# A change to a kernel

A Trainium2 kernel in Tile. Each change is traced through the code before it is run; then its result is given, and at the end why.

## The inputs

From the reference program:

~~~python
kernel_name = 'mk_gps_d1_gnn_r16_367c94'
~~~

The reference program's inputs, by name, type and shape:

~~~text
x: float32 [6250, 256]
src: int32 [100000]
dst: int32 [100000]
edge_weight: float32 [100000]
L0_gnn_W: float32 [256, 256]
L0_gnn_b: float32 [256]
L0_gnn_gamma: float32 [256]
L0_gnn_beta: float32 [256]
L0_mix_Wq: float32 [256, 256]
L0_mix_Wkv: float32 [512, 256]
L0_mix_Wproj: float32 [256, 256]
L0_mix_bproj: float32 [256]
L0_ffn_gate_w: float32 [256, 16]
L0_ffn_gate_b: float32 [16]
L0_ffn_w1: float32 [16, 256, 512]
L0_ffn_b1: float32 [16, 512]
L0_ffn_w2: float32 [16, 512, 256]
L0_ffn_b2: float32 [16, 256]
L0_ffn_gamma: float32 [256]
L0_ffn_beta: float32 [256]
~~~

## The kernel

This version passes the check below. Parts that the changes do not touch are left out, as marked.

~~~python
import heapq
from contextlib import ExitStack
import concourse.bass as bass
import concourse.tile as tile
from concourse import mybir
from concourse._compat import with_exitstack
from concourse.bass import IndirectOffsetOnAxis
from concourse.masks import make_identity
F32 = mybir.dt.float32
BF = mybir.dt.bfloat16
I32 = mybir.dt.int32
I16 = mybir.dt.int16
AF = mybir.ActivationFunctionType
OP = mybir.AluOpType
AX = mybir.AxisListType
P = 128
N = 6250
D = 256
NT = (N + P - 1) // P
NFULL = N // P
GRP = 4
NG = (NT + GRP - 1) // GRP
HEAD = 32
EPS = 1e-5
E_ALL = 100000
EP = 125
EC = E_ALL // EP
BLK = 256
NB = (E_ALL + NT * (BLK - 1)) // BLK
NCOL = NB * BLK // P
DEGC = 8
NE = 16
F = 512
FJ = F // P
KB = (2 * N + NE * (BLK - 1)) // BLK
WROW = 2 * F + FJ * D + FJ + D
def rows(t):
    return min(P, N - t * P)
def bucket(nc, pool, psum, key, n_buckets, n_blocks, pos, blk_of, ones, before):
    v = nc.vector
    p, n = key.shape
    cnt = pool.tile([p, n_buckets], F32, name="cnt")
    one_b = pool.tile([p, n], BF, name="one_b")
    v.memset(one_b, 1.0)
    v.memset(pos, 1.0)
    for t in range(n_buckets):
        hit = pool.tile([p, n], BF, name="hit", bufs=3)
        v.tensor_scalar(hit, key, float(t), None, op0=OP.is_equal, op1=OP.add,
                        accum_out=cnt[:, t:t + 1])
    tot = psum.tile([p, 64], F32, name="tot")
    nc.tensor.matmul(tot[:, :n_buckets], ones[:p, :p], cnt, start=True, stop=True)
    pre = psum.tile([p, 64], F32, name="pre")
    nc.tensor.matmul(pre[:, :n_buckets], before[:p, :p], cnt, start=True, stop=True)
    nblk_i = pool.tile([p, n_buckets], I32, name="nblk_i")
    v.tensor_scalar(nblk_i, tot[:, :n_buckets], float(BLK - 1), None, op0=OP.add)
    v.tensor_scalar(nblk_i, nblk_i, 8, None, op0=OP.logical_shift_right)
    nblk = pool.tile([p, n_buckets], F32, name="nblk")
    v.tensor_copy(nblk, nblk_i)
    first = pool.tile([p, n_buckets], F32, name="first")
    v.tensor_tensor_scan(first, ones[:p, :n_buckets], nblk, 0.0, op0=OP.mult, op1=OP.add)
    v.tensor_sub(first, first, nblk)
    base = pool.tile([p, n_buckets], F32, name="base")
    v.scalar_tensor_tensor(base, first, float(BLK), pre[:, :n_buckets], op0=OP.mult, op1=OP.add)
    for t in range(n_buckets):
        hit = pool.tile([p, n], BF, name="hit", bufs=3)
        v.tensor_scalar(hit, key, float(t), None, op0=OP.is_equal)
        run = pool.tile([p, n], F32, name="run", bufs=2)
        v.tensor_tensor_scan(run, one_b, hit, base[:, t:t + 1], op0=OP.mult, op1=OP.add)
        v.copy_predicated(pos, hit.bitcast(I16), run)
    iota_b = pool.tile([p, n_blocks], F32, name="iota_b")
    nc.gpsimd.iota(iota_b, pattern=[[1, n_blocks]], base=0, channel_multiplier=0,
                   allow_small_or_imprecise_dtypes=True)
    v.memset(blk_of, 0.0)
    for t in range(1, n_buckets):
        v.scalar_tensor_tensor(blk_of, iota_b, first[:, t:t + 1], blk_of, op0=OP.is_ge, op1=OP.add)
CPR = 8
EW = CPR * P
ER = (E_ALL + EW - 1) // EW
NCH = (E_ALL + P - 1) // P
NCA = ER * CPR
PADC = E_ALL - (ER - 1) * EW
NWIN = NCH // CPR + 2
HI = P // 16
HB = 168
LAG = 6
def group_of(c):
    return (c + CPR // 2) // CPR
def load_rows(eng, t, a):
    n = (ER - 2) * EW
    eng.dma_start(t[:ER - 2, :], a[:n].rearrange("(p c) -> p c", p=ER - 2))
    eng.dma_start(t[ER - 2:ER - 1, :], a[n:n + EW].rearrange("(p c) -> p c", p=1))
    eng.dma_start(t[ER - 1:ER, :PADC], a[n + EW:].rearrange("(p c) -> p c", p=1))
class Weave:
    def __init__(self):
        self.steps, self.count = [], 0
    def add(self, at, piece):
        heapq.heappush(self.steps, (at, self.count, piece))
        self.count += 1
    def run(self, slot):
        while self.steps and self.steps[0][0] <= slot:
            at, n, piece = heapq.heappop(self.steps)
            wait = next(piece, None)
            if wait is not None:
                heapq.heappush(self.steps, (slot + wait, n, piece))
@with_exitstack
def gps_layer(ctx: ExitStack, tc: tile.TileContext, x, src, dst, ew, **rest):
    nc = tc.nc
    v = nc.vector
    top = ctx.enter_context(tc.tile_pool(name="top", bufs=1))
    X = top.tile([P, NT, D], F32, name="X")
    rows3 = top.tile([P, 3, EW], F32, name="rows3")
    loc_e, src_e, ew_e = rows3[:ER, 0, :], rows3[:ER, 1, :].bitcast(I32), rows3[:ER, 2, :]
    flag = top.tile([1, 1], I32, name="flag")
    with tc.tile_pool(name="chk", bufs=1) as cp, \
            tc.tile_pool(name="chk_ps", bufs=1, space=bass.MemoryType.PSUM) as cps:
        dst_e = cp.tile([ER, EW], I32, name="dst_e")
        v.memset(dst_e[:, PADC:], N - 50)
        v.memset(ew_e[:, PADC:], 0.0)
        v.memset(src_e[:, PADC:], 0)
        load_rows(nc.sync, dst_e, dst)
        load_rows(nc.scalar, ew_e, ew)
        load_rows(nc.scalar, src_e, src)
        for t0 in range(0, NFULL, 8):
            nc.sync.dma_start(X[:, t0:t0 + 8, :],
                              x[t0 * P:(t0 + 8) * P, :].rearrange("(t p) c -> p t c", p=P))
        nc.sync.dma_start(X[:rows(NFULL), NFULL, :], x[NFULL * P:, :])
        lo = cp.tile([ER, CPR], F32, name="lo")
        nc.gpsimd.iota(lo, pattern=[[P // 2, 2], [0, CPR // 2]], base=-(P // 2), channel_multiplier=P // 2,
                       allow_small_or_imprecise_dtypes=True)
        v.tensor_tensor(loc_e.rearrange("p (j e) -> p j e", j=CPR),
                        dst_e.rearrange("p (j e) -> p j e", j=CPR),
                        lo[:, :, None].to_broadcast([ER, CPR, P]), op=OP.subtract)
        ends = cp.tile([ER, 2], F32, name="ends")
        v.tensor_reduce(ends[:, 0:1], loc_e, axis=AX.X, op=OP.max)
        v.tensor_reduce(ends[:, 1:2], loc_e, axis=AX.X, op=OP.min)
        outside = cp.tile([ER, 2], F32, name="outside")
        v.tensor_scalar(outside[:, 0:1], ends[:, 0:1], float(P), None, op0=OP.is_ge)
        v.tensor_scalar(outside[:, 1:2], ends[:, 1:2], 0.0, None, op0=OP.is_lt)
        one = cp.tile([ER, 1], F32, name="one")
        v.memset(one, 1.0)
        n_out = cps.tile([1, 2], F32, name="n_out")
        nc.tensor.matmul(n_out, one, outside, start=True, stop=True)
        tot = cp.tile([1, 1], F32, name="tot")
        v.tensor_reduce(tot, n_out, axis=AX.X, op=OP.add)
        v.tensor_scalar(flag, tot, 0.0, None, op0=OP.is_equal)
    ok = nc.values_load(flag[0:1, 0:1], min_val=0, max_val=1,
                        skip_runtime_bounds_check_because="a comparison's result")
    with tc.If(ok) as cmp:
        with tc.manual_schedule(engines={mybir.EngineType.PE, mybir.EngineType.DVE, mybir.EngineType.Activation,
                                         mybir.EngineType.SP}):
            windowed_layer(tc, X, rows3, **rest)
    with cmp.Else():
        general_layer(tc, X, src, dst, ew, **rest)
@with_exitstack
def windowed_layer(ctx: ExitStack, tc: tile.TileContext, X, rows3, W, b, gamma, beta, wqT, wkvT, wprojT, bproj,
                   gate_w, gate_b, experts, f_gamma, f_beta, out):
    nc = tc.nc
    v = nc.vector
    act = nc.scalar.activation
    loc_e, src_e, ew_e = rows3[:ER, 0, :], rows3[:ER, 1, :].bitcast(I32), rows3[:ER, 2, :]
    def bcast(ap, n):
        return bass.AP(tensor=ap.tensor, offset=ap.offset, ap=[[0, P], [1, n]])
    keep = ctx.enter_context(tc.tile_pool(name="w_keep", bufs=1))
    dram = ctx.enter_context(tc.tile_pool(name="w_dram", bufs=1, space=bass.MemoryType.DRAM))
    hs = dram.tile([N, D], F32, name="w_hs")
    xslots = dram.tile([KB * BLK, D], F32, name="w_xslots")
    yslots = dram.tile([KB * BLK, D], F32, name="w_yslots")
    def one(shape, name, dt=F32):
        return keep.tile(shape, dt, name=name)
    ident = one([P, P], "ident")
    make_identity(nc, ident)
    iota_row = one([P, P], "iota_row")
    nc.gpsimd.iota(iota_row, pattern=[[1, P]], base=0, channel_multiplier=0,
                   allow_small_or_imprecise_dtypes=True)
    iota_g = one([P, 2, P], "iota_g")
    nc.gpsimd.iota(iota_g[:, 0, :], pattern=[[-P // 2, 2], [1, P // 2]], base=P // 2, channel_multiplier=0,
                   allow_small_or_imprecise_dtypes=True)
    nc.gpsimd.iota(iota_g[:, 1, :], pattern=[[1, P]], base=0, channel_multiplier=0,
                   allow_small_or_imprecise_dtypes=True)
    iota_p = one([P, 1], "iota_p")
    nc.gpsimd.iota(iota_p, pattern=[[0, 1]], base=0, channel_multiplier=1,
                   allow_small_or_imprecise_dtypes=True)
    zero_b = one([P, 512], "zero_b", BF)
    v.memset(zero_b, 0.0)
    ones = one([P, P], "ones")
    v.memset(ones, 1.0)
    eps_t = one([P, 1], "eps_t")
    v.memset(eps_t, EPS)
    dinv = one([P, NT], "dinv")
    rsd = one([P, NT], "rsd")
    nmr = one([P, NT], "nmr")
    mv1 = one([P, NT, 2], "mv1")
    v.memset(mv1, 1.0)
    rs1 = one([P, NT], "rs1")
    nm1 = one([P, NT], "nm1")
    mv2 = one([P, NT, 2], "mv2")
    v.memset(mv2, 1.0)
    rs2 = one([P, NT], "rs2")
    nm2 = one([P, NT], "nm2")
    logits = one([P, NT, NE], "logits")
    w12 = one([P, NT, 2], "w12")
    slot_i = one([P, NT, 2], "slot_i", I32)
    wrow_i = one([P, KB], "wrow_i", I32)
    last = one([P, 2, D], "last")
    loc_t = one([P, NCA], "loc_t")
    w_t = one([P, NCA], "w_t")
    src_t = one([P, NCA], "src_t", I32)
    def stats(pool, mv, src_tile):
        r = src_tile.shape[0]
        st = pool.tile([P, 6], F32, name="bnst", bufs=4)
        v.bn_stats(st[:r], src_tile)
        v.bn_aggr(mv, st[:r])
    def inv_std(pool, rs, var):
        sd = pool.tile([P, rs.shape[1]], F32, name="sd", bufs=2)
        p = rs.shape[0]
        act(sd[:p], var, AF.Sqrt, bias=eps_t[:p], scale=1.0)
        v.reciprocal(rs, sd[:p])
    def minus_mean(nm, mv, rs):
        v.scalar_tensor_tensor(nm, mv[:, :, 0], -1.0, rs, op0=OP.mult, op1=OP.mult)
    with tc.tile_pool(name="deg", bufs=1) as sp, \
            tc.tile_pool(name="deg_ps", bufs=1, space=bass.MemoryType.PSUM) as sps:
        loc_i = sp.tile([P, NCA], I16, name="loc_i")
        def columns(rows_e, outs):
            for h in range(2):
                tp = sps.tile([P, CPR // 2, ER], F32, name="tpe", bufs=2)
                for j in range(CPR // 2):
                    c0 = (h * CPR // 2 + j) * P
                    nc.tensor.transpose(tp[:, j, :], rows_e[:, c0:c0 + P], ident[:ER, :ER])
                for o, copy in outs:
                    copy(o.rearrange("e (p j) -> e j p", j=CPR)[:, h * CPR // 2:(h + 1) * CPR // 2, :], tp)
        columns(loc_e, [(loc_i, v.tensor_copy), (loc_t, nc.scalar.copy)])
        columns(ew_e, [(w_t, nc.scalar.copy)])
        lo_i = sp.tile([P, NCA], I16, name="lo_i")
        hi_i = sp.tile([P, NCA], I16, name="hi_i")
        v.tensor_scalar(lo_i, loc_i, 15, None, op0=OP.bitwise_and)
        v.tensor_scalar(hi_i, loc_i, 4, None, op0=OP.logical_shift_right)
        lo_b = sp.tile([P, NCA], BF, name="lo_b")
        hi_b = sp.tile([P, NCA], BF, name="hi_b")
        v.tensor_copy(lo_b, lo_i)
        v.tensor_copy(hi_b, hi_i)
        w3 = sp.tile([P, 3, NCA], BF, name="w3")
        left = sp.tile([P, NCA], F32, name="left")
        v.tensor_copy(w3[:, 0, :], w_t)
        v.tensor_sub(left, w_t, w3[:, 0, :])
        v.tensor_copy(w3[:, 1, :], left)
        v.tensor_sub(left, left, w3[:, 1, :])
        v.tensor_copy(w3[:, 2, :], left)
        deg = sps.tile([16, 3, 512], F32, name="deg")
        for i in range(3):
            nc.tensor.matmul(deg[:, i, :3 * HB], zero_b[:, :16], zero_b[:, :3 * HB], start=True, stop=False)
        C = NCA // 2
        for c0 in range(0, NCA, C):
            lo1 = sp.tile([P, 16, C], BF, name="lo1", bufs=2)
            for i in range(16):
                v.tensor_scalar(lo1[:, i, :], lo_b[:, c0:c0 + C], float(i), None, op0=OP.is_equal)
            hw = sp.tile([P, HI, 3, C], BF, name="hw", bufs=2)
            for i in range(HI):
                for s in range(3):
                    v.scalar_tensor_tensor(hw[:, i, s, :], hi_b[:, c0:c0 + C], float(i), w3[:, s, c0:c0 + C],
                                           op0=OP.is_equal, op1=OP.mult)
            for c in range(c0, min(c0 + C, NCH)):
                g0 = 4 * group_of(c)
                h0 = g0
                while h0 < g0 + HI:
                    i = h0 // HB
                    h1 = min(g0 + HI, (i + 1) * HB)
                    nc.tensor.matmul(deg[:, i, (h0 - i * HB) * 3:(h1 - i * HB) * 3], lo1[:, :, c - c0],
                                     hw[:, h0 - g0:h1 - g0, :, c - c0].rearrange("p h s -> p (h s)"),
                                     start=False, stop=False)
                    h0 = h1
            if c0 == 0:
                sf = sp.tile([ER, EW], F32, name="sf")
                nc.scalar.copy(sf, src_e)
                columns(sf, [(src_t, nc.scalar.copy)])
        for i in range(3):
            nc.tensor.matmul(deg[:, i, :3 * HB], zero_b[:, :16], zero_b[:, :3 * HB], start=False, stop=True)
        for t in range(NT):
            stats(sp, mv1[:rows(t), t, :], X[:rows(t), t, :])
        inv_std(sp, rs1, mv1[:, :, 1])
        minus_mean(nm1, mv1, rs1)
        spread = sp.tile([16, 8, P], F32, name="spread")
        v.memset(spread, 0.0)
        for a in range(8):
            v.tensor_copy(spread[:, a, a * 16:(a + 1) * 16], ident[:16, :16])
        deg16 = sp.tile([16, 3, HB], F32, name="deg16")
        for i in range(3):
            v.tensor_reduce(deg16[:, i, :], deg[:, i, :3 * HB].rearrange("p (h s) -> p h s", s=3),
                            axis=AX.X, op=OP.add)
        dps = sps.tile([P, NT], F32, name="dps")
        d8 = deg16.rearrange("p i h -> p (i h)")[:, 4:4 + 8 * NT].rearrange("p (t a) -> p t a", a=8)
        for a in range(8):
            nc.tensor.matmul(dps, spread[:, a, :], d8[:, :, a], start=(a == 0), stop=(a == 7))
        sdeg = sp.tile([P, NT], F32, name="sdeg")
        act(sdeg, dps, AF.Sqrt, bias=ones[:, 0:1], scale=1.0)
        v.reciprocal(dinv, sdeg)
        v.tensor_mul(rsd, rs1, dinv)
        minus_mean(nmr, mv1, rsd)
    msg = ctx.enter_context(ExitStack())
    sums = msg.enter_context(tc.tile_pool(name="w_sums", bufs=1))
    AGG = sums.tile([P, NT, D], F32, name="AGG")
    TG = 7
    for t0 in range(0, NT, TG):
        for t in range(t0, t0 + TG):
            r = rows(t)
            if t % 5 < 2:
                act(AGG[:r, t, :], X[:r, t, :], AF.Identity, bias=nmr[:r, t:t + 1], scale=rsd[:r, t:t + 1])
            else:
                v.tensor_scalar(AGG[:r, t, :], X[:r, t, :], mv1[:r, t, 0:1], rsd[:r, t:t + 1],
                                op0=OP.subtract, op1=OP.mult)
        n = min(NFULL, t0 + TG) - t0
        nc.sync.dma_start(hs[t0 * P:(t0 + n) * P, :].rearrange("(t p) c -> p t c", p=P), AGG[:, t0:t0 + n, :])
        if n < TG:
            nc.sync.dma_start(hs[NFULL * P:, :], AGG[:rows(NFULL), NFULL, :])
    wp = msg.enter_context(tc.tile_pool(name="w_wts", bufs=1))
    def weight(ap, n, name):
        w = wp.tile([P, 2, n], F32, name=name)
        nc.scalar.dma_start(w, ap.rearrange("(k p) n -> p k n", p=P))
        return w
    wkv_sb = weight(wkvT, 2 * D, "wkv_sb")
    wq_sb = weight(wqT, D, "wq_sb")
    w_sb = weight(W, D, "w_sb")
    wproj_sb = weight(wprojT, D, "wproj_sb")
    gw = weight(gate_w, NE, "gw")
    par = wp.tile([P, 4, D], F32, name="par")
    for i, a in enumerate((b, gamma, beta, bproj)):
        nc.scalar.dma_start(par[:, i, :], bcast(a, D))
    gb = wp.tile([P, NE], F32, name="gb")
    nc.scalar.dma_start(gb, bcast(gate_b, NE))
    nc.scalar.dma_start(last[:, 0, :], bcast(f_gamma, D))
    nc.scalar.dma_start(last[:, 1, :], bcast(f_beta, D))
    mp = msg.enter_context(tc.tile_pool(name="w_msg", bufs=4))
    aps = msg.enter_context(tc.tile_pool(name="acc_ps", bufs=2, space=bass.MemoryType.PSUM))
    ps = msg.enter_context(tc.tile_pool(name="mix_ps", bufs=6, space=bass.MemoryType.PSUM))
    def bank(name):
        return ps.tile([P, 512], F32, name=name, tag="bank")
    def transposes(dst_ps, src_tile):
        r = src_tile.shape[0]
        for k in range(2):
            nc.tensor.transpose(dst_ps[:, k, :r], src_tile[:, k * P:(k + 1) * P], ident[:r, :r])
    v.tensor_scalar(par[:, 1:3, :], par[:, 1:3, :], 0.5, None, op0=OP.mult)
    heads = wp.tile([P, P], F32, name="heads")
    v.memset(heads, 0.0)
    for h in range(P // HEAD):
        v.memset(heads[h * HEAD:(h + 1) * HEAD, h * HEAD:(h + 1) * HEAD], 1.0)
    zero = wp.tile([P, 2 * D], F32, name="zero")
    v.memset(zero, 0.0)
    zero = zero[:, None, :].to_broadcast([P, 4, 2 * D])
    XA = 4
    xa = []
    for i in range(XA):
        xa.append(wp.tile([P, D + 1], F32, name=f"xa{i}"))
        v.memset(xa[i][:, D:], 1.0)
    M = wp.tile([P, 2, D], F32, name="M")
    ksum = wp.tile([P, D], F32, name="ksum")
    kx = []
    def attend(t):
        r = rows(t)
        xn = xa[t % XA]
        act(xn[:r, :D], X[:r, t, :], AF.Identity, bias=nm1[:r, t:t + 1], scale=rs1[:r, t:t + 1])
        yield 1
        tp = bank("tp").rearrange("p (k c) -> p k c", k=4)
        transposes(tp, xn[:r, :D])
        xnT = mp.tile([P, 2, P], F32, name="xnT", bufs=3)
        nc.scalar.copy(xnT[:, :, :r], tp[:, :2, :r])
        yield 2
        kp = bank("kp")
        for k in range(2):
            nc.tensor.matmul(kp[:r, :D], xnT[:, k, :r], wkv_sb[:, k, :D], start=(k == 0), stop=(k == 1))
        e = mp.tile([P, D], F32, name="e", bufs=3)
        v.tensor_scalar(e[:r], kp[:r, :D], 0.0, None, op0=OP.min)
        act(e[:r], e[:r], AF.Exp)
        yield 2
        kf = mp.tile([P, D], F32, name="kf", bufs=3)
        v.scalar_tensor_tensor(kf[:r], kp[:r, :D], 0.0, e[:r], op0=OP.max, op1=OP.add)
        yield 2
        if t == 0:
            kx.extend((bank("kx0"), bank("kx1")))
        for j in range(2):
            nc.tensor.matmul(kx[j][:, :D + 1], kf[:r, j * P:(j + 1) * P], xn[:r], start=(t == 0), stop=(t == NT - 1))
    def context():
        kxs = wp.tile([P, 2, D + 1], F32, name="kxs")
        for j in range(2):
            v.tensor_copy(kxs[:, j, :], kx[j][:, :D + 1])
        yield 2
        kxT = wp.tile([P, 2, D], F32, name="kxT")
        for j in range(2):
            tp = bank("tp").rearrange("p (k c) -> p k c", k=4)
            transposes(tp, kxs[:, j, :D])
            nc.scalar.copy(kxT[:, :, j * P:(j + 1) * P], tp[:, :2, :])
        diag = wp.tile([P, 2, P], F32, name="diag")
        for j in range(2):
            v.tensor_scalar(diag[:, j, :], ident, kxs[:, j, D:D + 1], None, op0=OP.mult)
        yield 3
        kp = bank("kp")
        for j in range(2):
            nc.tensor.matmul(kp[:, j * P:(j + 1) * P], ones, diag[:, j, :], start=True, stop=True)
        v.tensor_copy(ksum, kp[:, :D])
        cT = bank("cT")
        for j in range(2):
            for k in range(2):
                nc.tensor.matmul(cT[:, j * P:(j + 1) * P], wkv_sb[:, k, D + j * P:D + (j + 1) * P],
                                 kxT[:, k, j * P:(j + 1) * P], start=(k == 0), stop=(k == 1))
        cbd = wp.tile([P, 2, P], F32, name="cbd")
# ... lines 404 to 410 left out
    def residual(ts_):
        n = len(ts_)
        R = [rows(t) for t in ts_]
        mv = mp.tile([P, n, 2], F32, name="mv", bufs=2)
        rs = mp.tile([P, n], F32, name="rs", bufs=2)
        v.memset(mv, 1.0)
        xn, xgT, qh, e, q, h, qT = [], [], [], [], [], [], []
        for i, t in enumerate(ts_):
            r = R[i]
            xn.append(mp.tile([P, D], F32, name="xn", bufs=4))
            act(xn[i][:r], X[:r, t, :], AF.Identity, bias=nm1[:r, t:t + 1], scale=rs1[:r, t:t + 1])
            yield 1
        for i, t in enumerate(ts_):
# ... lines 424 to 427 left out
            xgT.append(mp.tile([P, 4, P], F32, name="xgT", bufs=4))
            nc.scalar.copy(xgT[i][:, :, :r], tp[:, :, :r])
            yield 1
        for i, t in enumerate(ts_):
# ... lines 432 to 437 left out
            e.append(mp.tile([P, D], F32, name="e", bufs=3))
            v.tensor_scalar(e[i][:r], qh[i][:r, :D], 0.0, None, op0=OP.min)
            act(e[i][:r], e[i][:r], AF.Exp)
            h.append(mp.tile([P, D], F32, name="h", bufs=4))
# ... lines 442 to 445 left out
            q.append(mp.tile([P, D], F32, name="q", bufs=3))
            v.scalar_tensor_tensor(q[i][:r], qh[i][:r, :D], 0.0, e[i][:r], op0=OP.max, op1=OP.add)
            qk = mp.tile([P, D], F32, name="qk", bufs=2)
            v.tensor_mul(qk[:r], q[i][:r], ksum[:r])
            den = mp.tile([P, 8], F32, name="den", bufs=2)
# ... lines 451 to 458 left out
            qT.append(mp.tile([P, 2, P], F32, name="qT", bufs=4))
# ... lines 460 to 481 left out
        for i, t in enumerate(ts_):
            r = R[i]
            y = mp.tile([P, D], F32, name="y2", bufs=2)
# ... lines 485 to 487 left out
            yT = mp.tile([P, 2, P], F32, name="yT", bufs=2)
# ... lines 489 to 491 left out
            for k in range(2):
                nc.tensor.matmul(gl[:r, :NE], yT[:, k, :r], gw[:, k, :], start=(k == 0), stop=(k == 1))
            v.tensor_add(logits[:r, t, :], gl[:r, :NE], gb[:r])
    weave = Weave()
    pitch = 3.5
# ... lines 497 to 507 left out
    NROW = 3 * EW // D
    hrows, hots, accs = {}, {}, {}
    slot = 0
    while slot < NCH + LAG or weave.steps:
        c = slot
        if c < NCH:
# ... lines 514 to 517 left out
            hots[c] = mp.tile([P, P], F32, name="hot", bufs=LAG + 4)
# ... lines 519 to 521 left out
        if 0 <= c < NCH:
# ... lines 523 to 525 left out
            if first:
                accs[g] = aps.tile([P, D], F32, name="acc")
# ... lines 528 to 542 left out
    before = one([P, P], "before")
    v.tensor_scalar(before, iota_row, iota_p, None, op0=OP.is_gt)
    with tc.tile_pool(name="w_gate", bufs=1) as gp, \
            tc.tile_pool(name="w_gate_ps", bufs=1, space=bass.MemoryType.PSUM) as gps:
        full = [P, NT, NE]
        ie = iota_row[:, None, :NE].to_broadcast(full)
        key = gp.tile([P, NT, 2], F32, name="key")
        top = gp.tile([P, NT, 2], F32, name="top")
        hit = gp.tile(full, F32, name="top_hit")
        for k in range(2):
            v.tensor_reduce(top[:, :, k], logits, axis=AX.X, op=OP.max)
            v.tensor_tensor(hit, logits, top[:, :, k:k + 1].to_broadcast(full), op=OP.is_lt)
            v.scalar_tensor_tensor(hit, hit, float(NE), ie, op0=OP.mult, op1=OP.add)
            v.tensor_reduce(key[:, :, k], hit, axis=AX.X, op=OP.min)
            if k == 0:
                v.tensor_tensor(hit, ie, key[:, :, 0:1].to_broadcast(full), op=OP.is_equal)
                v.scalar_tensor_tensor(logits, hit, -3.0e38, logits, op0=OP.mult, op1=OP.add)
        v.tensor_sub(w12[:, :, 1], top[:, :, 1], top[:, :, 0])
        ex = gp.tile([P, NT], F32, name="ex")
        act(ex, w12[:, :, 1], AF.Exp)
        tok = gp.tile([P, NT], F32, name="tok")
        nc.gpsimd.iota(tok, pattern=[[P, NT]], base=0, channel_multiplier=1,
                       allow_small_or_imprecise_dtypes=True)
        v.tensor_scalar(tok, tok, float(N), 64.0, op0=OP.is_ge, op1=OP.mult)
        keyb = gp.tile([P, 2 * NT], BF, name="keyb")
        v.tensor_tensor(keyb.rearrange("p (t k) -> p t k", k=2), key,
                        tok[:, :, None].to_broadcast([P, NT, 2]), op=OP.add)
        pos = gp.tile([P, 2 * NT], F32, name="kpos")
        blk_of = gp.tile([P, KB], F32, name="kblk")
# ... lines 572 to 574 left out
        for t in range(NT):
            r = rows(t)
            y = gp.tile([P, D], F32, name="y3", bufs=8)
# ... lines 578 to 585 left out
        den = gp.tile([P, NT], F32, name="den2")
# ... lines 587 to 589 left out
    with tc.tile_pool(name="w_ffn", bufs=2) as fp, \
            tc.tile_pool(name="w_ffn_ps", bufs=2, space=bass.MemoryType.PSUM) as ps:
        offs, wts, xss, xTs = [], {}, {}, {}
        def fetch(k):
            if k % 8 == 0:
                _, offs[:] = nc.values_load_multi_w_load_instructions(
                    wrow_i[0:1, k:k + 8], engines=[mybir.EngineType.SP], min_val=0,
                    max_val=(NE - 1) * P,
                    skip_runtime_bounds_check_because="a block's expert is 0 to NE - 1 by its count")
            wts[k] = fp.tile([P, WROW], F32, name="wt", bufs=4)
            nc.sync.dma_start(wts[k], experts[bass.ds(offs[k % 8], P), :])
            xss[k] = fp.tile([P, 2, D], F32, name="xs", bufs=4)
            nc.sync.dma_start(xss[k], xslots[k * BLK:(k + 1) * BLK, :].rearrange("(u p) c -> p u c", p=P))
        def turn(k):
            xs = xss.pop(k)
            tp = ps.tile([P, 2, BLK], F32, name="tp")
            for u in range(2):
                for c in range(2):
                    nc.tensor.transpose(tp[:, c, u * P:(u + 1) * P], xs[:, u, c * P:(c + 1) * P], ident)
            xTs[k] = fp.tile([P, 2, BLK], F32, name="xT")
            v.tensor_copy(xTs[k], tp)
# ... lines 611 to 613 left out
        for k in range(KB):
# ... lines 615 to 621 left out
            hT = fp.tile([P, FJ, BLK], F32, name="hT")
            for j in range(FJ):
                hp = ps.tile([P, BLK], F32, name="hp", bufs=3)
# ... lines 625 to 630 left out
            y = fp.tile([P, 2, D], F32, name="y")
            for u in range(2):
                yp = ps.tile([P, D], F32, name="yp")
# ... lines 634 to 638 left out
    with tc.tile_pool(name="w_fin", bufs=3) as fp:
        RG = 7
        parts, ys = {}, {}
        def collect(t):
            r = rows(t)
            for k in range(2):
                parts[t, k] = fp.tile([P, D], F32, name="part", bufs=16)
                nc.gpsimd.indirect_dma_start(
                    out=parts[t, k][:r], out_offset=None, in_=yslots,
                    in_offset=IndirectOffsetOnAxis(ap=slot_i[:r, t, k:k + 1], axis=0))
        for t in range(7):
            collect(t)
        for t0 in range(0, NT, RG):
            mv = fp.tile([P, RG, 2], F32, name="mv", bufs=2)
            rs = fp.tile([P, RG], F32, name="rs", bufs=2)
            v.memset(mv, 1.0)
            for t in range(t0, t0 + RG):
                r = rows(t)
                y = ys[t] = fp.tile([P, D], F32, name="y4", bufs=2 * RG)
# ... lines 658 to 667 left out
            for t in range(t0, t0 + RG):
# ... lines 669 to 671 left out
                o = fp.tile([P, D], F32, name="o", bufs=4)
# ... lines 673 to 675 left out
def general_layer(ctx: ExitStack, tc: tile.TileContext, X, src, dst, ew, W, b, gamma, beta, wqT, wkvT,
# ... lines 677 to 679 left out
    def bcast(ap, n):
        return bass.AP(tensor=ap.tensor, offset=ap.offset, ap=[[0, P], [1, n]])
    keep = ctx.enter_context(tc.tile_pool(name="keep", bufs=1))
    dram = ctx.enter_context(tc.tile_pool(name="dram", bufs=1, space=bass.MemoryType.DRAM))
    hs = dram.tile([N, D], F32, name="hs")
    slots = dram.tile([P * NCOL, 3], I32, name="slots")
    xslots = dram.tile([KB * BLK, D], F32, name="xslots")
    yslots = dram.tile([KB * BLK, D], F32, name="yslots")
    ident = keep.tile([P, P], F32, name="ident")
    make_identity(nc, ident)
    iota_row = keep.tile([P, P], F32, name="iota_row")
    nc.gpsimd.iota(iota_row, pattern=[[1, P]], base=0, channel_multiplier=0,
                   allow_small_or_imprecise_dtypes=True)
    iota_p = keep.tile([P, 1], F32, name="iota_p")
    nc.gpsimd.iota(iota_p, pattern=[[0, 1]], base=0, channel_multiplier=1,
                   allow_small_or_imprecise_dtypes=True)
    ones = keep.tile([P, P], F32, name="ones")
    v.memset(ones, 1.0)
    before = keep.tile([P, P], F32, name="before")
    v.tensor_scalar(before, iota_row, iota_p, None, op0=OP.is_gt)
    eps_t = keep.tile([P, 1], F32, name="eps_t")
    v.memset(eps_t, EPS)
    heads = keep.tile([P, P], F32, name="heads")
# ... lines 703 to 705 left out
    dinv = keep.tile([P, NT], F32, name="dinv")
    tile_off = keep.tile([P, NB], I32, name="tile_off")
    mv1 = keep.tile([P, NT, 2], F32, name="mv1")
    v.memset(mv1, 1.0)
    rs1 = keep.tile([P, NT], F32, name="rs1")
    logits = keep.tile([P, NT, NE], F32, name="logits")
    v.memset(logits, 0.0)
    w12 = keep.tile([P, NT, 2], F32, name="w12")
    slot_i = keep.tile([P, NT, 2], I32, name="slot_i")
    wrow_i = keep.tile([P, KB], I32, name="wrow_i")
    last = keep.tile([P, 2, D], F32, name="last")
    AGG = keep.tile([P, NT, D], F32, name="AGG")
    v.memset(AGG[:, NFULL, :], 0.0)
    def stats(pool, mv, src_tile):
        r = src_tile.shape[0]
        st = pool.tile([P, 6], F32, name="bnst", bufs=4)
        v.bn_stats(st[:r], src_tile)
        v.bn_aggr(mv, st[:r])
    def inv_std(pool, rs, var):
        sd = pool.tile([P, rs.shape[1]], F32, name="sd", bufs=2)
        p = rs.shape[0]
        nc.scalar.activation(sd[:p], var, AF.Sqrt, bias=eps_t[:p], scale=1.0)
        v.reciprocal(rs, sd[:p])
    def normalise(dst_tile, src_tile, mv, rs):
        v.tensor_scalar(dst_tile, src_tile, mv[:, 0:1], rs, op0=OP.subtract, op1=OP.mult)
    edge = ctx.enter_context(ExitStack())
    epool = edge.enter_context(tc.tile_pool(name="edge", bufs=1, side="right"))
    pack = epool.tile([EP, EC, 3], I32, name="pack")
    packf = pack.bitcast(F32)
    addr = epool.tile([EP, EC], I32, name="addr")
    with tc.tile_pool(name="sort", bufs=1) as sp, \
            tc.tile_pool(name="sort_ps", bufs=1, space=bass.MemoryType.PSUM) as sps:
        dst_i = sp.tile([EP, EC], I32, name="dst_i")
        src_i = sp.tile([EP, EC], I32, name="src_i")
        ew_t = sp.tile([EP, EC], F32, name="ew_t")
# ... lines 741 to 743 left out
        empty = sp.tile([P, NCOL * 3], I32, name="empty")
# ... lines 745 to 751 left out
        tid_i = sp.tile([EP, EC], I32, name="tid_i")
        v.tensor_scalar(tid_i, dst_i, 7, None, op0=OP.logical_shift_right)
        tid = sp.tile([EP, EC], BF, name="tid")
        v.tensor_copy(tid, tid_i)
        loc_i = sp.tile([EP, EC], I32, name="loc_i")
# ... lines 757 to 760 left out
        pos = sp.tile([EP, EC], F32, name="pos")
        blk_of = sp.tile([EP, NB], F32, name="blk_of")
        bucket(nc, sp, sps, tid, NT, NB, pos, blk_of, ones, before)
        v.tensor_scalar(tile_off[:EP], blk_of, float(D), None, op0=OP.mult)
        pos_i = sp.tile([EP, EC], I32, name="pos_i")
# ... lines 766 to 776 left out
        deg = sps.tile([P, 64], F32, name="deg")
        for c0 in range(0, EC, DEGC):
            loc = sp.tile([EP, DEGC, P], F32, name="loc", bufs=2)
            v.tensor_tensor(loc, packf[:, c0:c0 + DEGC, 1:2].to_broadcast([EP, DEGC, P]),
                            iota_row[:EP, None, :].to_broadcast([EP, DEGC, P]), op=OP.is_equal)
            wt = sp.tile([EP, DEGC, NT], F32, name="wt", bufs=2)
# ... lines 783 to 789 left out
        sdeg = sp.tile([P, NT], F32, name="sdeg")
# ... lines 791 to 796 left out
    apool = attn.enter_context(tc.tile_pool(name="attn", bufs=1))
    qT = apool.tile([P, 2, N], F32, name="qT")
    with tc.tile_pool(name="proj", bufs=2) as wp, \
            tc.tile_pool(name="proj_ps", bufs=2, space=bass.MemoryType.PSUM) as ps, \
            tc.tile_pool(name="ctx_ps", bufs=1, space=bass.MemoryType.PSUM) as cps:
        def weight(ap, n, name):
            w = wp.tile([P, 2, n], F32, name=name, bufs=1)
            nc.scalar.dma_start(w, ap.rearrange("(k p) n -> p k n", p=P))
            return w
# ... lines 806 to 809 left out
        for i in range(2):
            va = wp.tile([P, 2, P + 1], F32, name=f"vaug{i}", bufs=1)
            v.memset(va[:, :, P:], 1.0)
            vaug.append(va)
        ctx_ps = [cps.tile([P, 512], F32, name=f"ctx{j}") for j in range(2)]
        def elu1(dst_tile, src_ps, shape, name):
            r, n = src_ps.shape
            e = wp.tile(shape, F32, name=name, bufs=1)
            v.tensor_scalar(e[:r, :n], src_ps, 0.0, None, op0=OP.min)
            nc.scalar.activation(e[:r, :n], e[:r, :n], AF.Exp)
            v.scalar_tensor_tensor(dst_tile, src_ps, 0.0, e[:r, :n], op0=OP.max, op1=OP.add)
        for g in range(NG):
            t0, t1 = g * GRP, min(NT, (g + 1) * GRP)
            n = min(N, t1 * P) - t0 * P
            xnT = wp.tile([P, 2, GRP * P], F32, name="xnT", bufs=1)
            for t in range(t0, t1):
                r, o = rows(t), (t - t0) * P
                xn = wp.tile([P, D], F32, name="xn", bufs=3)
                normalise(xn[:r], X[:r, t, :], mv1[:r, t, :], rs1[:r, t:t + 1])
                tp = ps.tile([P, 2, P], F32, name="tp")
# ... lines 830 to 832 left out
                kv = ps.tile([P, 2 * D], F32, name="kv")
# ... lines 834 to 838 left out
                kf = wp.tile([P, D], F32, name="kf")
                elu1(kf[:r], kv[:r, :D], [P, D], "ke")
                hp = ps.tile([P, 512], F32, name="qh")
# ... lines 842 to 848 left out
            for j in range(2):
                qp = ps.tile([P, 512], F32, name="qh")
# ... lines 851 to 860 left out
        ctx_bd = wp.tile([P, 2, P], F32, name="ctx_bd", bufs=1)
        sum_bd = wp.tile([P, 2, P], F32, name="sum_bd", bufs=1)
# ... lines 863 to 865 left out
        for g in range(NG):
            n0, n1 = g * 512, min(N, (g + 1) * 512)
            n = n1 - n0
            for j in range(2):
                num = ps.tile([P, 512], F32, name="kv")
                nc.tensor.matmul(num[:, :n], ctx_bd[:, j, :], qT[:, j, n0:n1], start=True, stop=True)
                den = ps.tile([P, 512], F32, name="qh")
                nc.tensor.matmul(den[:, :n], sum_bd[:, j, :], qT[:, j, n0:n1], start=True, stop=True)
                inv = wp.tile([P, 512], F32, name="qe", bufs=1)
# ... lines 875 to 878 left out
    with tc.tile_pool(name="msg", bufs=4) as mp, \
            tc.tile_pool(name="msg_ps", bufs=4, space=bass.MemoryType.PSUM) as ps:
        es = mp.tile([P, NCOL, 3], I32, name="es", bufs=1)
# ... lines 882 to 885 left out
        for k in range(NB):
# ... lines 887 to 892 left out
            part = ps.tile([P, D], F32, name="part")
            for u in range(2):
                c = 2 * k + u
                hrow = mp.tile([P, D], F32, name="hrow", bufs=8)
# ... lines 897 to 899 left out
                hot = mp.tile([P, P], F32, name="hot")
# ... lines 901 to 905 left out
    with tc.tile_pool(name="res", bufs=3) as ep, \
            tc.tile_pool(name="res_ps", bufs=2, space=bass.MemoryType.PSUM) as ps:
        par = ep.tile([P, 4, D], F32, name="par", bufs=1)
        for i, a in enumerate((b, gamma, beta, bproj)):
            nc.scalar.dma_start(par[:, i, :], bcast(a, D))
        gb = ep.tile([P, NE], F32, name="gb", bufs=1)
        nc.scalar.dma_start(gb, bcast(gate_b, NE))
        wproj_sb = ep.tile([P, 2, D], F32, name="wproj_sb", bufs=1)
        nc.scalar.dma_start(wproj_sb, wprojT.rearrange("(k p) n -> p k n", p=P))
        gw = ep.tile([P, 2, NE], F32, name="gw", bufs=1)
        nc.scalar.dma_start(gw, gate_w.rearrange("(k p) n -> p k n", p=P))
        RG = 7
        for t0 in range(0, NT, RG):
            ts_ = range(t0, t0 + RG)
            mv = ep.tile([P, RG, 2], F32, name="mv", bufs=2)
            rs = ep.tile([P, RG], F32, name="rs", bufs=2)
# ... lines 922 to 929 left out
            mv2 = ep.tile([P, RG, 2], F32, name="mv2", bufs=2)
            rs2 = ep.tile([P, RG], F32, name="rs2", bufs=2)
            v.memset(mv2, 1.0)
            for t in ts_:
# ... lines 934 to 938 left out
                xn = ep.tile([P, D], F32, name="xn")
# ... lines 940 to 942 left out
                mix = ps.tile([P, D], F32, name="mix")
# ... lines 944 to 946 left out
                m = ep.tile([P, D], F32, name="m")
# ... lines 948 to 953 left out
            for t in ts_:
                r, i = rows(t), t - t0
                normalise(AGG[:r, t, :], X[:r, t, :], mv2[:r, i, :], rs2[:r, i:i + 1])
                tp = ps.tile([P, 2, P], F32, name="tp")
                for k in range(2):
                    nc.tensor.transpose(tp[:, k, :r], AGG[:r, t, k * P:(k + 1) * P], ident[:r, :r])
                yT = ep.tile([P, 2, P], F32, name="yT")
                nc.scalar.copy(yT[:, :, :r], tp[:, :, :r])
                gl = ps.tile([P, NE], F32, name="gl")
                for k in range(2):
                    nc.tensor.matmul(gl[:r], yT[:, k, :r], gw[:, k, :], start=(k == 0), stop=(k == 1))
                v.tensor_add(logits[:r, t, :], gl[:r], gb[:r])
    attn.close()
    with tc.tile_pool(name="gate", bufs=1) as gp, \
            tc.tile_pool(name="gate_ps", bufs=1, space=bass.MemoryType.PSUM) as gps:
        full = [P, NT, NE]
        ie = iota_row[:, None, :NE].to_broadcast(full)
        key = gp.tile([P, NT, 2], F32, name="key")
        top = gp.tile([P, NT, 2], F32, name="top")
        hit = gp.tile(full, F32, name="top_hit")
        for k in range(2):
            v.tensor_reduce(top[:, :, k], logits, axis=AX.X, op=OP.max)
            v.tensor_tensor(hit, logits, top[:, :, k:k + 1].to_broadcast(full), op=OP.is_lt)
            v.scalar_tensor_tensor(hit, hit, float(NE), ie, op0=OP.mult, op1=OP.add)
            v.tensor_reduce(key[:, :, k], hit, axis=AX.X, op=OP.min)
            if k == 0:
                v.tensor_tensor(hit, ie, key[:, :, 0:1].to_broadcast(full), op=OP.is_equal)
                v.scalar_tensor_tensor(logits, hit, -3.0e38, logits, op0=OP.mult, op1=OP.add)
        v.tensor_sub(w12[:, :, 1], top[:, :, 1], top[:, :, 0])
        ex = gp.tile([P, NT], F32, name="ex")
        nc.scalar.activation(ex, w12[:, :, 1], AF.Exp)
        den = gp.tile([P, NT], F32, name="den")
# ... lines 986 to 988 left out
        tok = gp.tile([P, NT], F32, name="tok")
        nc.gpsimd.iota(tok, pattern=[[P, NT]], base=0, channel_multiplier=1,
                       allow_small_or_imprecise_dtypes=True)
        v.tensor_scalar(tok, tok, float(N), 64.0, op0=OP.is_ge, op1=OP.mult)
        keyb = gp.tile([P, 2 * NT], BF, name="keyb")
        v.tensor_tensor(keyb.rearrange("p (t k) -> p t k", k=2), key,
                        tok[:, :, None].to_broadcast([P, NT, 2]), op=OP.add)
        pos = gp.tile([P, 2 * NT], F32, name="kpos")
        blk_of = gp.tile([P, KB], F32, name="kblk")
# ... lines 998 to 1008 left out
    with tc.tile_pool(name="ffn", bufs=2) as fp, \
            tc.tile_pool(name="ffn_ps", bufs=2, space=bass.MemoryType.PSUM) as ps:
        for k in range(KB):
            wt = fp.tile([P, WROW], F32, name="wt", bufs=3)
# ... lines 1013 to 1019 left out
            xs = fp.tile([P, 2, D], F32, name="xs", bufs=3)
            nc.sync.dma_start(xs, xslots[k * BLK:(k + 1) * BLK, :].rearrange("(u p) c -> p u c", p=P))
            tp = ps.tile([P, 2, BLK], F32, name="tp")
# ... lines 1023 to 1025 left out
            xT = fp.tile([P, 2, BLK], F32, name="xT")
            v.tensor_copy(xT, tp)
            hT = fp.tile([P, FJ, BLK], F32, name="hT")
            for j in range(FJ):
                hp = ps.tile([P, BLK], F32, name="hp")
# ... lines 1031 to 1034 left out
            y = fp.tile([P, 2, D], F32, name="y")
            for u in range(2):
                yp = ps.tile([P, D], F32, name="yp")
# ... lines 1038 to 1042 left out
    with tc.tile_pool(name="fin", bufs=3) as fp:
        RG = 7
        for t0 in range(0, NT, RG):
            mv = fp.tile([P, RG, 2], F32, name="mv", bufs=2)
            rs = fp.tile([P, RG], F32, name="rs", bufs=2)
            v.memset(mv, 1.0)
            for t in range(t0, t0 + RG):
                r = rows(t)
                y = AGG[:r, t, :]
                for k in range(2):
                    part = fp.tile([P, D], F32, name="part", bufs=6)
# ... lines 1054 to 1059 left out
            for t in range(t0, t0 + RG):
# ... lines 1061 to 1065 left out
                o = fp.tile([P, D], F32, name="o")
                v.tensor_add(o[:r], y, X[:r, t, :])
                nc.sync.dma_start(out[t * P:t * P + r, :], o[:r])
def kernel(**inputs):
# ... lines 1070 to 1090 left out
    for name, val in given.items():
        val = np.ascontiguousarray(val)
        arrays[f"in_{name}"] = val
        args[name] = nc.dram_tensor(f"in_{name}", val.shape, mybir.dt.from_np(val.dtype),
                                    kind="ExternalInput").ap()
    args["out"] = nc.dram_tensor("out_dram", (N, D), F32, kind="ExternalOutput").ap()
# ... lines 1097 to 1101 left out
~~~

## The check

Each version is built for the chip and then run in the instruction-level simulator with its race detector on. The run must end, and the outputs must be finite and agree with the reference within bounds. A version can fail by a data race, a semaphore race, a deadlock, NaN or inf, wrong values, a read of memory that it has not written, or a refusal by the build. The simulator fills memory that was never written with NaN and refuses most reads of bytes that still belong to an earlier tile. Tile gives a tile its slot at its first write; tiles of one tag take their slots in the order in which the code first writes them, while other ready work may be reordered; a deadlock over slots is found when the kernel is built. The race detector takes semaphore waits and drains, with what follows from them, as order. Queue order serves between TensorE's matmuls and transposes, except in the row-tile case below; on another engine it does not order a compute instruction's write after an earlier compute instruction's read, whatever the distance. It also counts as data races, when nothing orders them, two engines on one PSUM bank and 32-partition quadrant, reads included; two matmuls from different row tiles of one tiling mode into one bank and quadrant; and two Pool instructions in which different Q7 cores both read or both write the same 16 partitions, the cores being counted from each operand's start partition. A wait on an engine's compute instruction covers its earlier compute instructions. Most reads of SBUF or PSUM bytes last written under another tensor's name are refused, padding included.

## Change 1, to the kernel above

~~~diff
--- before.py
+++ after.py
@@ -114,7 +114,7 @@
     with tc.tile_pool(name="chk", bufs=1) as cp, \
             tc.tile_pool(name="chk_ps", bufs=1, space=bass.MemoryType.PSUM) as cps:
         dst_e = cp.tile([ER, EW], I32, name="dst_e")
-        v.memset(dst_e[:, PADC:], N - 50)
+        v.memset(dst_e[:, PADC:], N - 1)
         v.memset(ew_e[:, PADC:], 0.0)
         v.memset(src_e[:, PADC:], 0)
         load_rows(nc.sync, dst_e, dst)
@@ -198,6 +198,7 @@
     rs2 = one([P, NT], "rs2")
     nm2 = one([P, NT], "nm2")
     logits = one([P, NT, NE], "logits")
+    v.memset(logits[:, NFULL, :], 0.0)
     w12 = one([P, NT, 2], "w12")
     slot_i = one([P, NT, 2], "slot_i", I32)
     wrow_i = one([P, KB], "wrow_i", I32)
~~~

### Trace

1. The hunks.
   - Hunk 1: the pad value memset into `dst_e[:, PADC:]` goes from `N - 50` to `N - 1`. It touches `dst_e`, then `loc_e`, `ends`, `outside`, `flag` and the branch taken.
   - Hunk 2: adds a VectorE memset of `logits[:, NFULL, :]` (tile 48, [128, 16] F32) in `windowed_layer`. No pool, tag, shape or bank changes.

2. Sizes. EW = 8·128 = 1024, ER = ceil(100000/1024) = 98, PADC = 100000 − 97·1024 = 672. `load_rows` fills rows 0..95, row 96, and row 97 up to column 671. Only row 97, columns 672..1023, keeps the pad, so j runs from 5 to 7. The memset precedes the loads, which overwrite the same bytes in rows 0..96; Tile tracks that write after write.

3. Is the new pad inside its window? `lo` is −64 + 64p + 64·(j ≥ 4).
   - Row 0: −64 and 0. Row 48: 3008 and 3072. Row 97: 6144 and 6208.
   - New pad: 6249 − 6208 = 41, within [0, 128).
   - Old pad: 6200 − 6208 = −8, which `is_lt` 0 counts as outside. `n_out` was then nonzero, `flag` 0, and the old version always ran `general_layer`.

   So hunk 1 really changes the branch: `windowed_layer` may now run, if the real edges fit. With sorted destinations at 16 per node, row p's first half lies near 64p..64p+32 against a window 64p−64..64p+63, and its second half near 64p+32..64p+63 against 64p..64p+127. If the edges do not fit, the general path runs as before.

4. Does the pad edge corrupt the windowed degree? `w_t` comes from `ew_e`, whose pad is memset to 0.0; `src_e` is padded with 0, a legal row. Chunk 781 has group (781+4)//8 = 98 and `g0` = 392, so h runs 392..399: part i = 2, columns (392−336)·3 = 168 to 192, inside 3·HB = 504. Chunk 0 starts at h = 0; chunk 390 has group 49, h 196..203, all in part 1. `loc` 41 gives hi 2 and lo 9, multiplied by weight 0. `d8` takes h 4..395, and node 6249 sits at 4 + 390 = 394. The degree sum stays exact.

5. Are the windowed inputs fully written? `columns` transposes 98 rows at eight offsets, filling all 784 columns of `loc_t`, `w_t` and `src_t`. `mv1` and `mv2` are memset to 1.0, so rows 106..127 of tile 48 give finite `rs1`; `dps` is written on all partitions. `hs` gets tiles 0..47 in full and 106 rows of tile 48.

6. Which reads need `logits` rows 106..127 of tile 48? `v.tensor_reduce(top[:, :, k], logits, ...)` reads all 128 partitions, while `v.tensor_add(logits[:r, t, :], ...)` writes only 106 for t = 48. The added memset starts at partition 0, spans 16 fp32 columns and closes the hole under the name `logits`. Those rows then give `key` 0, and `tok` adds 64 (token 6144+106 = 6250 ≥ N), which matches no bucket; `pos` keeps 1.0 from its memset.

7. Could the memset land after the adds? It stands beside `v.memset(mv2, 1.0)`, before every `residual`, and all writers are VectorE under `manual_schedule`. Overlap on rows 0..105 is a tracked write after write in code order. `logits` lives in `w_keep` with `bufs=1` under its own name, so its earlier first write takes nobody's slot.

8. PSUM on the newly reachable path. deg stage: `tpe` 2, `deg` 3, `dps` 1, six banks. Message stage: `acc` 2 plus `bank` 6, eight. FFN: `tp` 2, `hp` 3, `yp` 2, seven. All fit, and the build already carried both branches. In `deg`, each part's zero matmul starts the group and later ones use `start=False`, so no bits are cleared midway. The two `cT` column groups run one after the other, so the clearing by the second start, which the Trainium skill's PSUM page describes as bits and not data, leaves the finished half intact.

9. Unwritten `w_xslots` rows would be NaN in the simulator. The filling, the weave and the scatter are in left-out lines; the printed `zero`, broadcast to [P, 4, 2·D], exists for some such fill. The main loop and the window drain are also partly left out. Nothing printed there depends on the pad beyond weight 0 and row 0.

10. Weighing. No printed fault was found. The riskiest new access is the full-partition `logits` reduction on the newly live path, closed by `v.memset(logits[:, NFULL, :], 0.0)`. The remaining risk lies in windowed code that the previous version did not execute. The forecast is a pass.

Verdict before the run: it passes the check (chance of passing: 85 in 100).

### Result

The version passed the check. It also gave the right result on a Trainium2 chip.

## Why change 1 passed

A near version read memory that it had not written, or went out of bounds:

~~~text
RuntimeError: Attempt to read data for sbuf tensor logits_152 (id: 31) accessed memory that's partially uninitialized
~~~

From that version to this one:

~~~diff
--- before.py
+++ after.py
@@ -199,4 +199,5 @@
     nm2 = one([P, NT], "nm2")
     logits = one([P, NT, NE], "logits")
+    v.memset(logits[:, NFULL, :], 0.0)
     w12 = one([P, NT, 2], "w12")
     slot_i = one([P, NT, 2], "slot_i", I32)
~~~

`N - 1` makes the windowed path reachable. Row 97's pad becomes 6249 − 6208 = 41, inside [0, 128). The old 6200 − 6208 = −8 was counted by `is_lt` 0, so `flag` was always 0 and `general_layer` ran, with its own `v.memset(logits, 0.0)` protecting the gate.

In `windowed_layer` the only printed fill from the residual stage is `v.tensor_add(logits[:r, t, :], ...)`. For tile 48, r = 6250 − 6144 = 106, so partitions 106 to 127 are left out. The gate's `v.tensor_reduce(top[:, :, k], logits, ...)` reads all 128. `v.memset(logits[:, NFULL, :], 0.0)` fills those 22 partitions before any add, on the same engine and under the same name. `tok` then adds 64 to their keys, so no bucket takes them.

The near version differs only by lacking that memset. Its message says `logits_152` "accessed memory that's partially uninitialized". The instruction is not named; the first gate `tensor_reduce` is likely. Since the general path clears its own `logits`, the message also indicates that the test edges passed the window test. The deciding rule, no read of unwritten memory, comes from the check's simulator and the message. The pad edge does no harm in the degree sum, as `ew_e` is padded with 0.0.

The trace in hindsight. Step 6 decided it, with step 3 showing why the path became live. Step 6 has one false phrase, "Those rows then give `key` 0": that holds for k = 0 only. After expert 0's logit is lowered by 3.0e38, k = 1 gives key 1. With `tok` the keys are 64 and 65, still matching none of the 16 buckets. Step 3 assumed sorted destinations and left the branch open; the near version's message settles that the windowed path runs. Step 9 rested on left-out lines for the slot fill, the weave and the drain; the pass settles them for this input, and the chip result was right too.

To carry over. When a changed constant makes a guarded branch reachable, check that branch's persistent tiles for a ragged last tile written on [:r] but read on all partitions, and see whether the clears of the branch that used to run are present there too.
